# First-layer message gating moved from VectorE to ScalarE as per-tile scaled copies, with a new gate semaphore

A Trainium2 kernel in raw Bass, reviewed for correctness before it was run.

## The reference

~~~python
import numpy as np
import jax
import jax.numpy as jnp
def _softmax(x, axis=-1):
    return jax.nn.softmax(x, axis=axis)
def _gelu(x):
    return jax.nn.gelu(x, approximate=True)
def _silu(x):
    return jax.nn.silu(x)
def _sigmoid(x):
    return jax.nn.sigmoid(x)
def _layernorm(x, axis=-1, eps=1e-05):
    m = jnp.mean(x, axis=axis, keepdims=True)
    v = jnp.var(x, axis=axis, keepdims=True)
    return (x - m) / jnp.sqrt(v + eps)
def _scatter_add(tgt, idx, src, axis=0):
    return tgt.at[idx].add(src)
def _segment_sum(src, seg, n):
    return jax.ops.segment_sum(src, seg, n)
kernel_name = 'mk_gnn_resnorm_d2_gnn_r8_e47116'
def setup_inputs(seed: int=0):
    np.random.seed(seed)
    _w = jnp.asarray
    def _rec_inputs():
        import jax
        import jax.numpy as jnp
        _gk = jax.random.key(seed)
        x = -0.0001006 + 1 * jax.random.normal(jax.random.fold_in(_gk, 1), (6250, 96), jnp.float32)
        src = jax.random.randint(jax.random.fold_in(_gk, 2), (100000,), 0, 6250, jnp.int32)
        dst = jax.random.randint(jax.random.fold_in(_gk, 3), (100000,), 0, 6250, jnp.int32)
        _o = jnp.argsort(dst, stable=True)
        src = src[_o]
        dst = dst[_o]
        edge_attr_32 = 0.000196303 + 1.00016 * jax.random.normal(jax.random.fold_in(_gk, 11), (100000, 32), jnp.float32)
        edge_weight = jax.random.uniform(jax.random.fold_in(_gk, 13), (100000,), jnp.float32, 0.0, 1)
        return (x, src, dst, edge_attr_32, edge_weight)
    x, src, dst, edge_attr_32, edge_weight = _rec_inputs()
    def _L0_gnn_setup():
        import jax, jax.numpy as jnp
        import numpy as np
        N, E = (6250, 100000)
        ND, ED = (96, 32)
        def _gelu(x):
            return jax.nn.gelu(x, approximate=False)
        key = jax.random.key(seed)
        ks = jax.random.split(key, 16)
        s = lambda fan_in: 1.0 / np.sqrt(fan_in)
        inp = {'x': jax.random.normal(ks[0], (N, ND), jnp.float32), 'edge_index': jax.random.randint(ks[1], (2, E), 0, N, jnp.int32), 'edge_attr': jax.random.normal(ks[2], (E, ED), jnp.float32), 'mW1': jax.random.uniform(ks[3], (ND + ED, ND), jnp.float32, -s(ND + ED), s(ND + ED)), 'mb1': jnp.zeros((ND,), jnp.float32), 'mW2': jax.random.uniform(ks[4], (ND, ND), jnp.float32, -s(ND), s(ND)), 'mb2': jnp.zeros((ND,), jnp.float32), 'gW1': jax.random.uniform(ks[5], (ND + ED, ND), jnp.float32, -s(ND + ED), s(ND + ED)), 'gb1': jnp.zeros((ND,), jnp.float32), 'gW2': jax.random.uniform(ks[6], (ND, 1), jnp.float32, -s(ND), s(ND)), 'gb2': jnp.zeros((1,), jnp.float32), 'uW1': jax.random.uniform(ks[7], (2 * ND, ND), jnp.float32, -s(2 * ND), s(2 * ND)), 'ub1': jnp.zeros((ND,), jnp.float32), 'uW2': jax.random.uniform(ks[8], (ND, ND), jnp.float32, -s(ND), s(ND)), 'ub2': jnp.zeros((ND,), jnp.float32), 'ln_g': jnp.ones((ND,), jnp.float32), 'ln_b': jnp.zeros((ND,), jnp.float32)}
        return inp
    _L0_gnn_all = _L0_gnn_setup()
    _L0_gnn_in = {k: v for k, v in _L0_gnn_all.items() if k in ('mW1', 'mb1', 'mW2', 'mb2', 'gW1', 'gb1', 'gW2', 'gb2', 'uW1', 'ub1', 'uW2', 'ub2', 'ln_g', 'ln_b')}
    del _L0_gnn_all
    def _L1_gnn_setup():
        import jax, jax.numpy as jnp
        import numpy as np
        N_NODES = 6250
        N_EDGES = 100000
        D_IN = 96
        D_OUT = 96
        key = jax.random.key(seed)
        k1, k2, k3 = jax.random.split(key, 3)
        x = jax.random.normal(k1, (N_NODES, D_IN), dtype=jnp.float32)
        edge_index = jax.random.randint(k2, (2, N_EDGES), 0, N_NODES, dtype=jnp.int64)
        edge_weight = jnp.ones((N_EDGES,), dtype=jnp.float32)
        W = jax.random.normal(k3, (D_IN, D_OUT), dtype=jnp.float32) * (1.0 / np.sqrt(D_IN))
        b = jnp.zeros((D_OUT,), dtype=jnp.float32)
        return {'x': x, 'edge_index': edge_index, 'edge_weight': edge_weight, 'W': W, 'b': b}
    _L1_gnn_all = _L1_gnn_setup()
    _L1_gnn_in = {k: v for k, v in _L1_gnn_all.items() if k in ('W', 'b')}
    del _L1_gnn_all
    return {'x': x, 'src': src, 'dst': dst, 'edge_attr_32': edge_attr_32, 'edge_weight': edge_weight, 'L0_gnn_mW1': _L0_gnn_in['mW1'], 'L0_gnn_mb1': _L0_gnn_in['mb1'], 'L0_gnn_mW2': _L0_gnn_in['mW2'], 'L0_gnn_mb2': _L0_gnn_in['mb2'], 'L0_gnn_gW1': _L0_gnn_in['gW1'], 'L0_gnn_gb1': _L0_gnn_in['gb1'], 'L0_gnn_gW2': _L0_gnn_in['gW2'], 'L0_gnn_gb2': _L0_gnn_in['gb2'], 'L0_gnn_uW1': _L0_gnn_in['uW1'], 'L0_gnn_ub1': _L0_gnn_in['ub1'], 'L0_gnn_uW2': _L0_gnn_in['uW2'], 'L0_gnn_ub2': _L0_gnn_in['ub2'], 'L0_gnn_ln_g': _L0_gnn_in['ln_g'], 'L0_gnn_ln_b': _L0_gnn_in['ln_b'], 'L1_gnn_W': _L1_gnn_in['W'], 'L1_gnn_b': _L1_gnn_in['b']}
def reference(x, src, dst, edge_attr_32, edge_weight, L0_gnn_mW1, L0_gnn_mb1, L0_gnn_mW2, L0_gnn_mb2, L0_gnn_gW1, L0_gnn_gb1, L0_gnn_gW2, L0_gnn_gb2, L0_gnn_uW1, L0_gnn_ub1, L0_gnn_uW2, L0_gnn_ub2, L0_gnn_ln_g, L0_gnn_ln_b, L1_gnn_W, L1_gnn_b):
    import jax
    import jax.numpy as jnp
    def _L0_gnn_ref(x, edge_index, edge_attr, mW1, mb1, mW2, mb2, gW1, gb1, gW2, gb2, uW1, ub1, uW2, ub2, ln_g, ln_b):
        import jax, jax.numpy as jnp
        import numpy as np
        N, E = (6250, 100000)
        ND, ED = (96, 32)
        def _gelu(x):
            return jax.nn.gelu(x, approximate=False)
        src, dst = (edge_index[0], edge_index[1])
        edge_input = jnp.concatenate([x[src], edge_attr], axis=-1)
        messages = _gelu(edge_input @ mW1 + mb1) @ mW2 + mb2
        gates = jax.nn.sigmoid(_gelu(edge_input @ gW1 + gb1) @ gW2 + gb2)
        aggregated = jax.ops.segment_sum(messages * gates, dst, num_segments=x.shape[0])
        combined = jnp.concatenate([x, aggregated], axis=-1)
        update = _gelu(combined @ uW1 + ub1) @ uW2 + ub2
        h = x + update
        mu = jnp.mean(h, axis=-1, keepdims=True)
        var = jnp.mean(jnp.square(h - mu), axis=-1, keepdims=True)
        return (h - mu) * jax.lax.rsqrt(var + 1e-05) * ln_g + ln_b
    def _L1_gnn_ref(x, edge_index, edge_weight, W, b):
        import jax, jax.numpy as jnp
        import numpy as np
        N_NODES = 6250
        N_EDGES = 100000
        D_IN = 96
        D_OUT = 96
        N = x.shape[0]
        row, col = (edge_index[0], edge_index[1])
        loop = jnp.arange(N, dtype=edge_index.dtype)
        row = jnp.concatenate([row, loop])
        col = jnp.concatenate([col, loop])
        ew = jnp.concatenate([edge_weight, jnp.ones((N,), dtype=edge_weight.dtype)])
        deg = jax.ops.segment_sum(ew, col, num_segments=N)
        dinv = jnp.where(deg > 0, jax.lax.rsqrt(deg), 0.0)
        norm = dinv[row] * ew * dinv[col]
        h = x @ W
        msg = h[row] * norm[:, None]
        out = jax.ops.segment_sum(msg, col, num_segments=N)
        return out + b
    edge_index = jnp.stack([src, dst])
    x = _layernorm(x + _L0_gnn_ref(x, edge_index, edge_attr_32, L0_gnn_mW1, L0_gnn_mb1, L0_gnn_mW2, L0_gnn_mb2, L0_gnn_gW1, L0_gnn_gb1, L0_gnn_gW2, L0_gnn_gb2, L0_gnn_uW1, L0_gnn_ub1, L0_gnn_uW2, L0_gnn_ub2, L0_gnn_ln_g, L0_gnn_ln_b), axis=-1)
    x = _layernorm(x + _L1_gnn_ref(x, edge_index, edge_weight, L1_gnn_W, L1_gnn_b), axis=-1)
    return x
_drawn_inputs = setup_inputs
def setup_inputs(seed=0):
    import zlib
    import numpy as np
    out = dict(_drawn_inputs(seed))
    spreads = {'L0_gnn_mb1': (0.0, 0.428),
     'L0_gnn_mb2': (0.0, 0.1),
     'L0_gnn_gb1': (0.0, 2.0),
     'L0_gnn_ub1': (0.0, 0.314),
     'L0_gnn_ub2': (0.0, 0.1),
     'L0_gnn_ln_g': (1.0, 0.2),
     'L0_gnn_ln_b': (0.0, 0.1),
     'L1_gnn_b': (0.0, 0.1)}
    factors = {'edge_attr_32': 3.863, 'L0_gnn_gW1': 8.0, 'L0_gnn_gW2': 8.0}
    for name, (base, spread) in spreads.items():
        noise = np.random.default_rng([zlib.crc32(name.encode()), seed]).standard_normal(out[name].shape)
        drawn = base * np.exp(spread * noise) if base else spread * noise
        out[name] = jnp.asarray(drawn.astype(out[name].dtype))
    for name, factor in factors.items():
        out[name] = (out[name] * factor).astype(out[name].dtype)
    return out
~~~

## The kernel before

This version passed the check below.

Parts that the change does not touch are left out, as marked.

~~~python
import concourse.bass as bass
from concourse import mybir
from contextlib import ExitStack
P = 128
N, E = 6250, 100000
ND, ED = 96, 32
TG = 8
GE = TG * P
TURNS = -(-E // (2 * GE))
NG = 2 * TURNS
NT = NG * TG
NB = -(-N // P)
NP = NB * P
W = 72
NW = -(-NP // W)
AW = NP + 2 * W
VC = ND + 2
HC = 2 * ND
SLOTS = 8
ROUNDS = NG // SLOTS
LEFT = NG % SLOTS
LAG = 2
LAST = 4
REST = NT - -(-E // P)
WD = 10
HH = -(-NB // 2)
HW = HH * WD
TW = TG * WD
EARLY = (3, 5, 7, 9)
RUNS = ((0, 1), (10, 1), (12, 7), (20, 3), (24, 1), (26, 1), (28, 1), (30, 1), (32, 1), (34, 1), (36, 1),
# ... lines 31 to 33 left out
DENSE = [g for first, n in RUNS for g in range(first, first + n)]
PAIRS = (1, 1) + 22 * (2,) + (1, 1)
NTURN = len(PAIRS)
BUFFER = (0, 2, 1)
NU = len(BUFFER)
UNITS = [sorted(range(sum(PAIRS[0:q]), sum(PAIRS[0:q + 1])), key=lambda d: BUFFER[d % NU]) for q in range(NTURN)]
NE = len(EARLY)
DONE_B = 39
LATE_B = NB - DONE_B
LATE_C = LATE_B * WD
GATHERED = list(EARLY) + [g for g in range(NG) if g not in DENSE and g not in EARLY]
CELL_AT = 2
BATCHES = NG - CELL_AT
MADE = 4
TWOS = MADE // 2 * BATCHES
READY = 2
SPILLS = [len(range(r, TWOS, READY)) for r in range(READY)]
CELLS = 2 * HW
EARLY_IN = {1: (0, 1), 3: (2, 3)}
EARLY_TURN = list(EARLY_IN)
TAKES = (0, 1, 4) + 21 * (2,) + (1, 2)
HOTS = 6
TURN_AFTER, PLACE_AFTER, SUMS_AFTER = (5, 3), (11, 7), 32
MAX_TURN = 6
TAIL = 3
LATE_TILES = 2
WCH = 26
CHUNK = 7
CHUNKS = NB // CHUNK
CHUNK_AT = [max(1, 2 * CHUNK * c - 2) for c in range(CHUNKS)]
EPS = 1e-5
ROOT_SEED = float(0x5F3759DF)
# ... lines 66 to 90 left out
def gnn_kernel(nc, t, out):
    fp32, i32, bf16 = mybir.dt.float32, mybir.dt.int32, mybir.dt.bfloat16
    ALU = mybir.AluOpType
    ACT = mybir.ActivationFunctionType
    AX = mybir.AxisListType.X
    ds = bass.ds
    x1s_table = nc.dram_tensor("x1s_table", [NP, ND], fp32, kind="Internal").ap()
    x1s_early = nc.dram_tensor("x1s_early", [(DONE_B + 1) * P, ND], fp32, kind="Internal").ap()
    b_table = nc.dram_tensor("b_table", [len(DENSE) * P, TG * CELLS], fp32, kind="Internal").ap()
    ctx = ExitStack()
    with ctx:
        def sb(name, shape, dt=fp32):
            return ctx.enter_context(nc.sbuf_tensor(name, shape, dt))
        def sem(name):
            return ctx.enter_context(nc.semaphore(name))
# ... lines 106 to 108 left out
        RING = 2 * MADE
        CELLS_AT = RING * 3 * P // 2
        READY_AT = CELLS_AT + RING * CELLS // 2
        EARLY_B = 2 * TG * LATE_C
        EARLY_LOW = EARLY_B + 2 * LATE_B * TW
        PAST_EARLY = EARLY_LOW + 2 * TG * P
# ... lines 115 to 143 left out
        UNIT = TG * CELLS
        EDGES = 2 * (GE + TG * HC + TG * VC)
# ... lines 146 to 162 left out
        feat = [edges_1[:, GE * u:GE * (u + 1)] for u in range(2)]
        hid = [edges_1[:, HID0 + TG * HC * u:HID0 + TG * HC * (u + 1)].rearrange("p (k c) -> p k c", k=TG) for u in range(2)]
        vals = [edges_1[:, VALS0 + TG * VC * u:VALS0 + TG * VC * (u + 1)].rearrange("p (k c) -> p k c", k=TG) for u in range(2)]
        unit_b = [large[:, UNIT * i:UNIT * (i + 1)] for i in BUFFER]
        stored_b = large[:, 0:NU * UNIT].rearrange("p (u h k x) -> p u h k x", u=NU, h=2, k=TG)
# ... lines 168 to 177 left out
        logit = [sb(f"logit{u}", [P, TG]) for u in range(2)]
        squash = [sb(f"squash{u}", [P, TG]) for u in range(2)]
        prod = sb("prod", [P, TG, ND])
        hot_ring = hot + [prod[:, :, 0:W]] + [a[:, 0:TG * W].rearrange("p (k w) -> p k w", k=TG)
# ... lines 182 to 194 left out
        w_part = sb("w_part", [P, NT, 3], bf16)
        far_rel = sb("far_rel", [P, TG])
        far_hot = shared[:, 3520:3520 + TG * W].rearrange("p (k w) -> p k w", k=TG)
        agg_t = sb("agg_t", [ND, 2 * P])
        h = sb("h", [P, LAST, ND])
        h_g = sb("h_g", [P, LAST, ND])
        h2 = sb("h2", [P, LAST, ND])
        h2_c = sb("h2_c", [P, LAST, ND])
        spare_g, spare_2, spare_c = [a[0:TW, :, :].rearrange("p m c -> p (m c)") for a in (h_g, h2, h2_c)]
        sum_rows = spare_g[:, 0:2 * ND]
        hot_node = spare_g[:, 2 * ND:2 * (ND + W)].rearrange("p (m w) -> p m w", m=2)
        early_rows = spare_2[:, 0:NE * ND].rearrange("p (e c) -> p e c", e=NE)
        early_node = spare_c[:, 0:NE * W].rearrange("p (e w) -> p e w", e=NE)
        xs = sb("xs", [P, ND])
        stats = sb("stats", [P, LAST + 2, 6])
        mv = sb("mv", [P, LAST + 2, 2])
        rin = sb("rin", [P, 2 * LAST + 2])
        root = sb("root", [P, 2 * LAST + 2])
        step = sb("step", [P, 2 * LAST + 2])
        deg = sb("deg", [P, LAST])
        def psum(name):
            return ctx.enter_context(nc.psum_tensor(name, [P, 512], fp32))
        def psum_pair(name):
            return ctx.enter_context(nc.psum_tensor(name, [P, 2, 512], fp32))
        ps_pair = [psum_pair("ps_xt"), psum_pair("ps_hid")]
        ps_xt, ps_hid = [[pair[:, k, :] for k in range(2)] for pair in ps_pair]
        XT, HID = range(2)
        ps_win = psum("ps_win")
        ps_fix = psum("ps_fix")
        ps_bt = psum("ps_bt")
        ps_bn = psum("ps_bn")
        places_ps = ps_fix[:, 0:HW]
        gw2_ps = ps_fix[:, HW:HW + ND]
        gate_ps = [ps_fix[:, HW + ND + TG * u:HW + ND + TG * (u + 1)] for u in range(2)]
        tile_low_ps = [bank[:, 0:NT // 2] for bank in (ps_bt, ps_win)]
        node_ps = ps_bt[0:TW, NT // 2:NT // 2 + NG]
        weight_ps = ps_fix[:, HW:HW + TG * WCH]
        s_win_in = sem("s_win_in")
        s_dst = sem("s_dst")
        s_w1 = sem("s_w1")
        s_wts = sem("s_wts")
        s_nodes = [sem(f"s_nodes{c}") for c in range(CHUNKS)]
        s_const = sem("s_const")
        s_fill = sem("s_fill")
        s_chain = sem("s_chain")
        s_spread = sem("s_spread")
        s_bcast = sem("s_bcast")
        s_steer = sem("s_steer")
        s_spread8 = sem("s_spread8")
        s_bcast8 = sem("s_bcast8")
        s_bias = sem("s_bias")
        s_idx = [sem(f"s_idx{m}") for m in range(2)]
        s_edge = [sem(f"s_edge{u}") for u in range(2)]
        s_rows = [sem(f"s_rows{v}") for v in range(SLOTS)]
        s_xt = sem("s_xt")
        s_feat = sem("s_feat")
        s_pre = sem("s_pre")
        s_gelu = sem("s_gelu")
        s_logit = sem("s_logit")
        s_squash = sem("s_squash")
        s_vals = sem("s_vals")
        s_win = sem("s_win")
        s_acc = sem("s_acc")
        s_far_hot = sem("s_far_hot")
        s_far_win = sem("s_far_win")
        s_wsum = sem("s_wsum")
        s_agg = sem("s_agg")
        s_aggc = sem("s_aggc")
        s_upre = sem("s_upre")
        s_ugelu = sem("s_ugelu")
        s_upd = sem("s_upd")
        s_updr = sem("s_updr")
        s_xs = sem("s_xs")
        s_xst = sem("s_xst")
        s_xstc = sem("s_xstc")
        s_xsw = sem("s_xsw")
        s_rows2 = [sem(f"s_rows2{v}") for v in range(SLOTS)]
        s_hot2 = sem("s_hot2")
        s_win2 = [sem(f"s_win2{u}") for u in range(2)]
        s_acc2 = sem("s_acc2")
        s_win3 = sem("s_win3")
        s_hot_n = sem("s_hot_n")
        s_zero = sem("s_zero")
        s_zeroed = sem("s_zeroed")
        s_early = sem("s_early")
        s_rows_last = sem("s_rows_last")
        s_early_hot = sem("s_early_hot")
        s_early_cells = sem("s_early_cells")
        s_early_out = sem("s_early_out")
        s_early_sums = sem("s_early_sums")
        s_early_rows = sem("s_early_rows")
        s_early_node = sem("s_early_node")
        s_tile_hot = sem("s_tile_hot")
        s_tile_cells = sem("s_tile_cells")
        s_tile_out = sem("s_tile_out")
# ... lines 290 to 303 left out
        def at(eng, place):
            return place if isinstance(place, int) else eng.snap(place)
        def nodes_landed(eng, b, n, every):
            if isinstance(b, int):
                for c in range(CHUNKS):
                    if (every and b == 0) or (not every and CHUNK * c in range(b, b + n)):
                        eng.wait_ge(s_nodes[c], 48)
        def wait(eng, s, count):
            if not isinstance(count, int) or count > 0:
                eng.wait_ge(s, count)
        def run(eng, step1, step2, end1, usual2, even=None, odd=None, block1_a=None, block1_b=None, close1=None, finish1=None,
# ... lines 315 to 318 left out
            def general(step, first, block_a, block_b, close, finish):
# ... lines 320 to 324 left out
                for v in range(LEFT):
                    step(ROUNDS, v, False, None)
                if close is not None:
                    close()
                block_a(0)
                with eng.Fori(1, NB) as b:
                    block_a(b)
                    if block_b is not None:
                        block_b(b - 1)
                if block_b is not None:
                    block_b(NB - 1)
                if finish is not None:
                    finish()
            step1(0, 0, True, None)
# ... lines 339 to 368 left out
        WTS = [(w1[:, 0:ND], t["mW1"]), (w1[:, ND:HC], t["gW1"]),
# ... lines 370 to 382 left out
        def _(sp):
# ... lines 384 to 402 left out
            def load(d, h):
                if d < len(DENSE):
                    half = slice(TG * HW * h, TG * HW * (h + 1))
                    sp.dma_start(unit_b[d % NU][:, half], b_table[P * d:P * (d + 1), half]).then_inc(s_loaded[d % NU][h], 16)
            def outputs(q):
                for first, n, ready, _ in PARTS:
# ... lines 409 to 527 left out
        def _(pe):
# ... lines 529 to 535 left out
            def window(g, u, easy, lhs, rws, acc_sem, win_sem, far_hot_sem, far_win_sem):
# ... lines 537 to 544 left out
                with pe.If(more > 0):
                    done = pe.value_load(steer[0:1, ds(2 * NG + g, 1)], min_val=0, max_val=NW * NG)
                    with pe.Fori(1, more + 1) as w:
                        pe.wait_ge(far_hot_sem, done + w)
                        for k in range(TG):
                            mm = nc.tensor.matmul(ps_win[0:rws, 0:W], lhs[:, k, :], far_hot[:, k, :],
                                                  start=(k == 0), stop=(k == TG - 1))
                        mm.then_inc(far_win_sem, 1)
            def window1(g, u, easy):
                pe.wait_ge(s_vals, g + 1)
                window(g, u, easy, vals[u], VC, s_acc, s_win, s_far_hot, s_far_win)
            def transposes(k, v):
# ... lines 557 to 562 left out
            def step1(k, v, easy, b):
# ... lines 564 to 575 left out
                for half in range(2):
                    if half == 0:
# ... lines 578 to 583 left out
                        pe.wait_ge(s_feat, g + 1)
                    wait(pe, s_gelu, 2 * g + half)
                    for j in range(2):
                        nc.tensor.matmul(ps_hid[j][:, 0:2 * HC], ones_b[:, :], flat(b1_split[:, :, :]), start=True, stop=False)
# ... lines 588 to 759 left out
            def gathered_of(turn):
                for col, g in enumerate(turn):
                    if g not in DENSE:
                        gathered_sums(GATHERED.index(g), PLACE[g], col)
            def usual2():
# ... lines 765 to 785 left out
                gathered_sums(len(GATHERED) - 1, PLACE[GATHERED[-1]], len(TURNS2[-1]) - 1)
                outputs(NTURN - 1)
            run(pe, step1, step2, end1, usual2, even=LAG + 6, odd=LAG, block1_a=block1a, block1_b=lambda b: block1b(b, False),
                close1=close1, block2_a=block2)
        @block.scalar
        def _(act):
            def copy_rows(g, u):
                act.wait_ge(s_xt, g + 1)
                nc.scalar.activation(feat[u][0:ND, :].rearrange("p (m c) -> p m c", m=2), ps_pair[0][0:ND, :, :], ACT.Copy).then_inc(s_feat, 1)
            def step1(k, v, easy, b):
                g, u = SLOTS * k + v, v % 2
                if isinstance(g, int) and g == 0:
                    copy_rows(0, 0)
                wait(act, s_vals, g - 1)
                beside = spaced([] if b is None else [None, lambda: block1b(b)] if u == 0 else
                                [lambda: copy_sums(b, 1), None, lambda: upd_gelu(b, 1)])
                building = easy and g >= CELL_AT
                n = g - CELL_AT if building else None
                if building:
                    two_copy(2 * n, XT)
                for half in range(2):
                    act.wait_ge(s_pre, 2 * g + half + 1)
                    nc.scalar.activation(flat(hid[u][:, 4 * half:4 * half + 4, :]).rearrange("p (j c) -> p j c", j=2),
                                         ps_pair[1][:, :, 0:2 * HC], ACT.Gelu).then_inc(s_gelu, 1)
                    if half == 0 and not (isinstance(g, int) and g == NG - 1):
                        copy_rows(g + 1, 1 - u)
                    if half == (0 if isinstance(g, int) and g == NG - 1 else u) and not (isinstance(g, int) and g == 0):
                        squash1(g - 1, 1 - u)
                    for also in beside[2 * half:2 * half + 2]:
                        if also is not None:
                            also()
                if building:
                    two_copy(2 * n + 1, HID)
                if not (isinstance(g, int) and g >= NG - 2):
                    act.dma_start(feat[u][ND:P, :], edge_view[:, ds(g + 2, 1), :].rearrange("p o c -> p (o c)")).then_inc(s_edge[u], 16)
            def squash1(g, u):
                act.wait_ge(s_logit, g + 1)
                nc.scalar.activation(squash[u][:, :], logit[u][:, :], ACT.Tanh, bias=half_gb2[:, :], scale=0.5).then_inc(s_squash, 1)
            def copy_sums(b, n):
                wait(act, s_upd, b)
                act.wait_ge(s_agg, b + n)
                nc.scalar.activation(agg_t[:, 0:P * n], ps_bt[0:ND, 0:P * n], ACT.Copy).then_inc(s_aggc, n)
                nc.scalar.activation(upd_t[ND:VC, 0:P * n], acc1[ND:VC, ds(P * b, P * n)], ACT.Copy).then_inc(s_wsum, n)
            def upd_gelu(b, n):
                act.wait_ge(s_upre, b + n)
                nc.scalar.activation(upd_t[0:ND, 0:P * n], ps_bt[0:ND, P * n:2 * P * n], ACT.Gelu).then_inc(s_ugelu, n)
            def block1a(b):
                copy_sums(b, 1)
                upd_gelu(b, 1)
            def two_copy(i, pair):
                act.wait_ge(s_tile_cells, i + 1)
                if i == 0:
                    act.wait_ge(s_zeroed, 16)
                wait(act, s_stored[i % READY], 16 * (i // READY))
                nc.scalar.activation(ready_b[i % READY].rearrange("p (h m x) -> p m h x", h=2, m=2),
                                     ps_pair[pair][:, :, 0:CELLS].rearrange("p m (h x) -> p m h x", h=2), ACT.Copy).then_inc(s_tile_out, 1)
            def close1():
                squash1(NG - 1, 1)
            def end1():
                squash1(NG - 1, 1)
                copy_sums(NB - 2, 2)
                upd_gelu(NB - 2, 2)
                for b in (NB - 2 * LAST, NB - LAST):
                    for m in range(0, LAST, 2):
                        act.wait_ge(s_xs, b + m + 1)
                        act.dma_start(x1s_view[:, b + m, :], x_nat[:, b + m, :]).then_inc(s_xsw, 16)
                    act.wait_ge(s_xst, b + LAST)
                    nc.scalar.activation(acc1[0:ND, P * b:P * (b + LAST)], ps_bt[0:ND, 0:P * LAST], ACT.Copy).then_inc(s_xstc, LAST)
            def block1b(b, easy=True):
                b = at(act, b)
                act.wait_ge(s_xs, b + 1)
                act.dma_start(x1s_view[:, ds(b, 1), :], x_nat[:, ds(b, 1), :] if easy else xs[:, :].rearrange("p (o c) -> p o c", o=1)).then_inc(s_xsw, 16)
                act.wait_ge(s_xst, b + 1)
                nc.scalar.activation(acc1[0:ND, ds(P * b, P)], ps_bt[0:ND, 2 * P:3 * P], ACT.Copy).then_inc(s_xstc, 1)
            def step2(k, v, easy, b):
                pass
            def block2(b, added, n=1):
                act.wait_ge(s_acc2, added)
                wait(act, s_fin, b)
                nc.scalar.activation(agg_t[:, 0:P * n], acc1[0:ND, ds(P * b, P * n)], ACT.Copy).then_inc(s_sum2, n)
            def block2b(b):
                b = at(act, b)
                act.wait_ge(s_y, b + 1)
                act.dma_start(out_view[:, ds(b, 1), :], y[:, 0:1, :]).then_inc(s_out, 16)
            def last_outputs():
                for m in range(1, TAIL, 2):
                    act.wait_ge(s_y, NB - TAIL + m + 1)
                    act.dma_start(out_view[:, NB - TAIL + m, :], h[:, m, :]).then_inc(s_out, 16)
            def turned(q):
                act.wait_ge(s_turned, q + 1)
                wait(act, s_win3, PLACE[TURNS2[q - 1][-1]] + 1 if q else 0)
                n = ND * len(UNITS[q])
                nc.scalar.activation(sum_rows[:, 0:n], ps_bt[0:TW, 0:n], ACT.Copy).then_inc(s_rowsumc, 1)
            def dense2(q):
                if q > 0:
                    turned(q - 1)
                act.wait_ge(s_rowsum, q + 1)
                nc.scalar.activation(sum_cols[:, 0:TW * len(UNITS[q])], raw_sums(q), ACT.Copy).then_inc(s_raw, 1)
            def early_part(es):
                for e in es:
                    act.wait_ge(s_early_cells, 2 * e + 2)
                    wait(act, s_early_sums, e - 1)
                    for m in range(2):
                        half = ps_hid[m][:, 0:TG // 2 * LATE_C].rearrange("p (k c j) -> p c k j", k=TG // 2, j=WD)
                        made = early_b[e % 2].rearrange("p (c m k j) -> p c m k j", m=2, k=TG // 2, j=WD)[:, :, m, :, :]
                        done = nc.scalar.activation(made, half, ACT.Copy)
                    done.then_inc(s_early_out, 1)
                act.wait_ge(s_early_sums, es[-1] + 1)
                nc.scalar.activation(early_rows[:, es[0]:es[-1] + 1, :],
                                     ps_hid[0][0:TW, 0:2 * ND].rearrange("p (e c) -> p e c", c=ND),
                                     ACT.Copy).then_inc(s_early_rows, 1)
            def usual2():
                for q in range(NTURN):
# ... lines 899 to 907 left out
        def _(dve):
# ... lines 909 to 935 left out
            nc.vector.tensor_copy(uw2[:, ND:ND + 1], ident[0:VC + 1, VC - 1:VC]).then_inc(s_fill, 1)
            nc.vector.tensor_reduce(over[:, :], lies[:, :], AX, ALU.add)
            link(nc.vector.tensor_tensor(chosen[:, :], chosen[:, :], ident[0:NG, 0:NG], ALU.mult))
            nc.vector.tensor_reduce(is_dense[:, :], chosen[:, :], AX, ALU.add)
            nc.vector.tensor_copy(places_ps, iota_i[:, :])
            nc.vector.tensor_copy(due[:, :], due_i[:, :])
# ... lines 942 to 948 left out
            nc.vector.scalar_tensor_tensor(spread[:, 3 * NG:3 * NG + 1], over[:, :], is_dense[:, :], spread[:, 3 * NG:3 * NG + 1],
                                           ALU.mult, ALU.add)
            nc.vector.tensor_scalar(spread[:, 2 * NG:3 * NG], before[0:NG, :], extra[:, :], None, ALU.mult).then_inc(s_spread, 1)
            nc.vector.tensor_tensor(spread8[:, :, :], ident[0:NG, 0:NG].rearrange("p (g o) -> p g o", o=1).to_broadcast([NG, NG, TG]),
                                    lo8[:, :].rearrange("p (o k) -> p o k", o=1).to_broadcast([NG, NG, TG]), ALU.mult)
            nc.vector.scalar_tensor_tensor(node8[:, :, :], lo8[:, :].rearrange("p (k o) -> p k o", o=1).to_broadcast([NG, TG, WD]),
                                           lo[:, :], places_ps[0:NG, 0:WD].rearrange("p (o w) -> p o w", o=1).to_broadcast([NG, TG, WD]),
                                           ALU.subtract, ALU.add).then_inc(s_spread8, 1)
            dve.wait_ge(s_bcast, 1)
            nc.vector.tensor_copy(steer[0:1, :], ps_bn[0:1, 0:3 * NG + 1])
# ... lines 959 to 978 left out
            nc.vector.tensor_copy(gw2_ps, gw2[:, :])
            link(nc.vector.tensor_scalar(half_gb2[:, :], gb2[:, :], 0.5, None, ALU.mult))
            nc.vector.memset(step[:, 1:2], 0.0).then_inc(s_steer, 1)
            nc.vector.memset(acc1[:, :], 0.0)
            def column(ap):
                return ap.rearrange("p (k o) -> p k o", o=1)
            dve.wait_ge(s_idx[0], 16)
# ... lines 986 to 1000 left out
            nc.vector.tensor_copy(src_early[:, :].rearrange("p (e k) -> p e k", k=TG), of_early(low8))
            nc.vector.scalar_tensor_tensor(cell[:, :, 0:1], column(high8), float(WD), column(rel8), ALU.mult, ALU.add)
            for k in range(3):
                nc.vector.drain()
                nc.vector.tensor_copy(w_part[:, :, k:k + 1], column(w_rest))
                if k < 2:
                    nc.vector.drain()
                    nc.vector.tensor_copy(column(w_hi), w_part[:, :, k:k + 1])
                    nc.vector.drain()
                    nc.vector.tensor_tensor(w_rest, w_rest, w_hi, ALU.subtract)
            nc.vector.tensor_scalar(cell[:, :, 1:2], cell[:, :, 0:1], float(-HW), None, ALU.add)
            nc.vector.tensor_scalar(cell_early[:, :].rearrange("p (e k) -> p e k", k=TG),
                                    of_early(cell[:, :, 0:1].rearrange("p t o -> p (t o)")), float(-DONE_B * WD), None, ALU.add).then_inc(s_bcast8, 1)
            def over_window(ap):
                return ap.rearrange("p (k o) -> p k o", o=1).to_broadcast([P, TG, W])
            def one_hot(place, rel):
                return nc.vector.tensor_tensor(
                    place[:, :, :], over_window(rel),
                    places_ps[:, 0:W].rearrange("p (o w) -> p o w", o=1).to_broadcast([P, TG, W]), ALU.is_equal)
            def weigh_hot(place, g, easy):
                if easy:
                    by = weight_ps[:, TG * (g % WCH):TG * (g % WCH + 1)]
                else:
                    by = weight[:, ds(TG * g, TG)]
                return nc.vector.tensor_tensor(place[:, :, :], place[:, :, :], over_window(by), ALU.mult)
            def take_window(acc, rws, g, u, easy, win_sem, win_count, acc_sem, far_hot_sem, far_win_sem, weigh):
                first_node = dve.value_load(steer[0:1, ds(g, 1)], min_val=0, max_val=NP - 1)
                nc.vector.drain()
                dve.wait_ge(win_sem, win_count)
                added = nc.vector.tensor_tensor(acc[0:rws, ds(first_node, W)], acc[0:rws, ds(first_node, W)],
                                                ps_win[0:rws, 0:W], ALU.add)
                if easy:
                    added.then_inc(acc_sem, 1)
                    return
                more = dve.value_load(steer[0:1, ds(NG + g, 1)], min_val=0, max_val=NW - 1)
                with dve.If(more > 0):
                    done = dve.value_load(steer[0:1, ds(2 * NG + g, 1)], min_val=0, max_val=NW * NG)
                    with dve.Fori(1, more + 1) as w:
                        nc.vector.drain()
                        nc.vector.tensor_scalar(far_rel[:, :], dst_rel[:, ds(TG * g, TG)], win_off[:, ds(w, 1)], None,
                                                ALU.subtract)
                        nc.vector.drain()
                        if weigh:
                            one_hot(far_hot, far_rel[:, :])
                            nc.vector.drain()
                            weigh_hot(far_hot, g, False).then_inc(far_hot_sem, 1)
                        else:
                            one_hot(far_hot, far_rel[:, :]).then_inc(far_hot_sem, 1)
                        dve.wait_ge(far_win_sem, done + w)
                        node = nc.s_assert_within(dve.snap(first_node + w * W), 0, AW - W)
                        nc.vector.tensor_tensor(acc[0:rws, ds(node, W)], acc[0:rws, ds(node, W)],
                                                ps_win[0:rws, 0:W], ALU.add)
                nc.vector.drain()
                nc.vector.memset(far_rel[:, 0:1], 0.0).then_inc(acc_sem, 1)
            def rsqrt(n):
                v, r, s = rin[:, 0:n], root[:, 0:n], step[:, 0:n]
                nc.vector.drain()
                nc.vector.tensor_scalar(r.bitcast(i32), v.bitcast(i32), -0.5, ROOT_SEED, ALU.mult, ALU.add)
                for _ in range(3):
                    nc.vector.drain()
                    nc.vector.scalar_tensor_tensor(s, r, -0.5, r, ALU.mult, ALU.mult)
                    nc.vector.drain()
                    nc.vector.tensor_tensor(s, s, v, ALU.mult)
                    nc.vector.drain()
                    nc.vector.scalar_tensor_tensor(r, s, 1.5, r, ALU.add, ALU.mult)
                nc.vector.drain()
            def window1(g, u, easy):
                take_window(acc1, VC, g, u, easy, s_win, g + 1, s_acc, s_far_hot, s_far_win, False)
            def gate1(g, u):
                dve.wait_ge(s_squash, g + 1)
                nc.vector.tensor_scalar(gate_ps[u], squash[u][:, :], 0.5, 0.5, ALU.mult, ALU.add)
                nc.vector.drain()
                nc.vector.tensor_copy(vals[u][:, :, ND:ND + 1], column(gate_ps[u]))
                nc.vector.tensor_tensor(vals[u][:, :, 0:ND], hid[u][:, :, 0:ND],
                                        column(gate_ps[u]).to_broadcast([P, TG, ND]), ALU.mult).then_inc(s_vals, 1)
            def step1(k, v, easy, b):
                g, u = SLOTS * k + v, v % 2
                if u == 0 and not (isinstance(g, int) and g == 0):
                    gate1(g - 1, 1)
                if not (isinstance(g, int) and g < 2):
                    window1(g - 2, u, easy)
                one_hot(hot[u], dst_rel[:, ds(TG * g, TG)])
                nc.vector.tensor_tensor(vals[u][:, :, ND + 1:VC], column(weight[:, ds(TG * g, TG)]),
                                        column(places_ps[:, 0:1]).to_broadcast([P, TG, 1]), ALU.add)
                if u == 1:
                    gate1(g - 1, 0)
                if b is not None:
                    pair1(b)
                if easy and g + 1 == CELL_AT:
                    tile_hots(0)
                dve.wait_ge(s_gelu, 2 * g + 2)
                nc.vector.tensor_tensor(prod[:, :, :], hid[u][:, :, ND:HC],
                                        gw2_ps.rearrange("p (o c) -> p o c", o=1).to_broadcast([P, TG, ND]), ALU.mult)
                nc.vector.drain()
                nc.vector.tensor_reduce(logit[u][:, :], prod[:, :, :], AX, ALU.add).then_inc(s_logit, 1)
                if easy and CELL_AT < g + 2 < NG:
                    tile_hots(g + 2 - CELL_AT)
            def place_hots(g, ks, place):
                shape = [P, 2 * len(ks), HW]
                cells = cell[:, TG * g + ks[0]:TG * g + ks[-1] + 1, :].rearrange("p k (h o) -> p (k h) o", o=1)
                return nc.vector.tensor_tensor(place, cells.to_broadcast(shape),
                                               places_ps.rearrange("p (o w) -> p o w", o=1).to_broadcast(shape), ALU.is_equal)
            def hots(g, ks, low, place):
                t0 = TG * g
                wide = places_ps[:, 0:P].rearrange("p (o c) -> p o c", o=1).to_broadcast([P, 3, P])
                for i, k in enumerate(ks):
                    nc.vector.scalar_tensor_tensor(low[:, i, :, :], wide, src_low[:, t0 + k:t0 + k + 1],
                                                   column(w_part[:, t0 + k, :]).to_broadcast([P, 3, P]), ALU.is_equal, ALU.mult)
                return place_hots(g, ks, place)
            def early_hots(e, m):
# ... lines 1111 to 1113 left out
                for k in ks:
                    nc.vector.tensor_scalar(early_low[e % 2][:, k, :], places_ps[:, 0:P], src_early[:, TG * e + k:TG * e + k + 1],
                                            weight[:, t0 + k:t0 + k + 1], ALU.is_equal, ALU.mult)
                shape = [P, TG // 2, LATE_C]
                nc.vector.tensor_tensor(early_place[e % 2][:, ks[0]:ks[-1] + 1, :], column(cell_early[:, TG * e + ks[0]:TG * e + ks[-1] + 1]).to_broadcast(shape),
                                        places_ps[:, 0:LATE_C].rearrange("p (o w) -> p o w", o=1).to_broadcast(shape),
                                        ALU.is_equal).then_inc(s_early_hot, 1)
            def early_nodes():
# ... lines 1122 to 1142 left out
            def block1_sums(firsts, seconds, easy):
# ... lines 1144 to 1148 left out
                if n_a:
                    these = ds(firsts[0], n_a)
                    nodes_landed(dve, firsts[0], n_a, not easy)
                    dve.wait_ge(s_upd, firsts[-1] + 1)
                    slot = (firsts[0] - (NB - LAST)) % LAST if easy else 0
                    sums = ps_bn[:, VC * slot:VC * (slot + n_a)].rearrange("p (m c) -> p m c", c=VC)
                    nc.vector.tensor_tensor(h[:, 0:n_a, :], x_nat[:, these, :], sums[:, :, 0:ND], ALU.add)
                    nc.vector.tensor_scalar(column(deg[:, 0:n_a]), sums[:, :, ND:ND + 1], 1.0, 0.0, ALU.add, ALU.is_gt)
                    nc.vector.tensor_scalar(column(rin[:, n:n + n_a]), sums[:, :, ND:ND + 1], 1.0, 1e-30, ALU.add,
                                            ALU.max).then_inc(s_updr, n_a)
                    nc.vector.tensor_tensor(x1b[:, these, :], x_nat[:, these, :],
                                            ln_b[:, :].rearrange("p (o c) -> p o c", o=1).to_broadcast([P, n_a, ND]), ALU.add)
                nc.vector.drain()
                for m in range(n_a):
# ... lines 1163 to 1166 left out
                nc.vector.drain()
                nc.vector.tensor_scalar(column(rin[:, 0:n]), mv[:, 0:n, 1:2], EPS, None, ALU.add)
                for m in range(n_a):
                    nc.vector.scalar_tensor_tensor(h_g[:, m, :], h[:, m, :], mv[:, m, 0:1], ln_g[:, :], ALU.subtract, ALU.mult)
                for m in range(n_b):
                    nc.vector.tensor_scalar(h2_c[:, m, :], h2[:, m, :], mv[:, n_a + m, 0:1], None, ALU.subtract)
            def block1_rows(firsts, seconds, easy):
# ... lines 1174 to 1176 left out
                for m, b in enumerate(seconds):
# ... lines 1178 to 1181 left out
                    nc.vector.tensor_scalar(row(x_nat, b) if easy else xs[:, :], h2_c[:, m, :], root_b, dinv[:, ds(b, 1)], ALU.mult,
                                            ALU.mult).then_inc(s_xs, 1)
                for m, b in enumerate(seconds):
                    root_b = root[:, n_a + m:n_a + m + 1]
# ... lines 1186 to 1232 left out
            def usual2():
                dve.wait_ge(s_zeroed, 16)
                for q, turn in enumerate(TURNS2):
# ... lines 1236 to 1261 left out
                    for col, g in enumerate(turn):
# ... lines 1263 to 1271 left out
                        sums = last_sums() if g == GATHERED[-1] else ps_win[0:ND, W * col:W * (col + 1)]
                        nc.vector.tensor_tensor(acc1[0:ND, ds(node, W)], acc1[0:ND, ds(node, W)], sums, ALU.add).then_inc(s_acc2, 1)
                for b, n, ready, _ in PARTS:
                    if ready == NTURN - 1:
# ... lines 1276 to 1279 left out
            def block2_sum(blocks):
                n = len(blocks)
                nc.vector.drain()
                for m, b in enumerate(blocks):
                    if m == 0:
                        dve.wait_ge(s_fin, blocks[-1] + 1)
                    nc.vector.scalar_tensor_tensor(h[:, m, :], ps_bn[:, VC * m:VC * m + ND], dinv[:, ds(b, 1)],
                                                   x1b[:, ds(b, 1), :].rearrange("p o c -> p (o c)"),
                                                   ALU.mult, ALU.add).then_inc(s_finr, 1)
            def block2_norm(blocks):
                n = len(blocks)
# ... lines 1291 to 1303 left out
                for m in range(n):
                    nc.vector.tensor_scalar(made[:, m, :], h[:, m, :], mv[:, m, 0:1], root[:, m:m + 1], ALU.subtract,
                                            ALU.mult).then_inc(s_y, 1)
            run(dve, step1, step2, end1, usual2, even=LAG + 1, block1_a=lambda b: block1a(b, False), close1=close1, finish1=finish1,
                block2_a=lambda b: block2([b]), close2=close2)
N_CONST = 8
IDX_FIRST = 2 * TG
def kernel(**inputs):
# ... lines 1312 to 1316 left out
    EPAD = NT * P
# ... lines 1318 to 1344 left out
    t = {k[3:]: nc.dram_tensor(k, v.shape, mb.dt.from_np(v.dtype), kind="ExternalInput").ap() for k, v in arrays.items()}
    out = nc.dram_tensor("out_nodes", (NP, ND), mb.dt.float32, kind="ExternalOutput").ap()
# ... lines 1347 to 1350 left out
~~~

## The change

The change takes the wide multiply of messages by gates off VectorE in the first layer's edge loop. VectorE now makes only the gate column, 0.5·tanh + 0.5, straight into column ND of `vals`, and raises `s_gate`. ScalarE then writes the gated messages as eight Copy activations per group, each with a per-partition `scale` taken from that column, and raises `s_vals` itself. The PSUM staging `gate_ps` and the drain and copy around it go away.

~~~diff
--- before.py
+++ after.py
@@ -224,9 +224,8 @@
         ps_bt = psum("ps_bt")
         ps_bn = psum("ps_bn")
         places_ps = ps_fix[:, 0:HW]
         gw2_ps = ps_fix[:, HW:HW + ND]
-        gate_ps = [ps_fix[:, HW + ND + TG * u:HW + ND + TG * (u + 1)] for u in range(2)]
         tile_low_ps = [bank[:, 0:NT // 2] for bank in (ps_bt, ps_win)]
         node_ps = ps_bt[0:TW, NT // 2:NT // 2 + NG]
         weight_ps = ps_fix[:, HW:HW + TG * WCH]
         s_win_in = sem("s_win_in")
@@ -252,8 +251,9 @@
         s_gelu = sem("s_gelu")
         s_logit = sem("s_logit")
         s_squash = sem("s_squash")
         s_vals = sem("s_vals")
+        s_gate = sem("s_gate")
         s_win = sem("s_win")
         s_acc = sem("s_acc")
         s_far_hot = sem("s_far_hot")
         s_far_win = sem("s_far_win")
@@ -815,13 +815,20 @@
                         if also is not None:
                             also()
                 if building:
                     two_copy(2 * n + 1, HID)
+                    if half == u and not (isinstance(g, int) and g == 0):
+                        gated(g - 1, 1 - u)
                 if not (isinstance(g, int) and g >= NG - 2):
                     act.dma_start(feat[u][ND:P, :], edge_view[:, ds(g + 2, 1), :].rearrange("p o c -> p (o c)")).then_inc(s_edge[u], 16)
             def squash1(g, u):
                 act.wait_ge(s_logit, g + 1)
                 nc.scalar.activation(squash[u][:, :], logit[u][:, :], ACT.Tanh, bias=half_gb2[:, :], scale=0.5).then_inc(s_squash, 1)
+            def gated(g, u):
+                act.wait_ge(s_gate, g + 1)
+                for k in range(TG):
+                    done = nc.scalar.activation(vals[u][:, k, 0:ND], hid[u][:, k, 0:ND], ACT.Copy, scale=vals[u][:, k, ND:ND + 1])
+                done.then_inc(s_vals, 1)
             def copy_sums(b, n):
                 wait(act, s_upd, b)
                 act.wait_ge(s_agg, b + n)
                 nc.scalar.activation(agg_t[:, 0:P * n], ps_bt[0:ND, 0:P * n], ACT.Copy).then_inc(s_aggc, n)
@@ -840,10 +847,12 @@
                 nc.scalar.activation(ready_b[i % READY].rearrange("p (h m x) -> p m h x", h=2, m=2),
                                      ps_pair[pair][:, :, 0:CELLS].rearrange("p m (h x) -> p m h x", h=2), ACT.Copy).then_inc(s_tile_out, 1)
             def close1():
                 squash1(NG - 1, 1)
+                gated(NG - 1, 1)
             def end1():
                 squash1(NG - 1, 1)
+                gated(NG - 1, 1)
                 copy_sums(NB - 2, 2)
                 upd_gelu(NB - 2, 2)
                 for b in (NB - 2 * LAST, NB - LAST):
                     for m in range(0, LAST, 2):
@@ -1067,13 +1076,9 @@
             def window1(g, u, easy):
                 take_window(acc1, VC, g, u, easy, s_win, g + 1, s_acc, s_far_hot, s_far_win, False)
             def gate1(g, u):
                 dve.wait_ge(s_squash, g + 1)
-                nc.vector.tensor_scalar(gate_ps[u], squash[u][:, :], 0.5, 0.5, ALU.mult, ALU.add)
-                nc.vector.drain()
-                nc.vector.tensor_copy(vals[u][:, :, ND:ND + 1], column(gate_ps[u]))
-                nc.vector.tensor_tensor(vals[u][:, :, 0:ND], hid[u][:, :, 0:ND],
-                                        column(gate_ps[u]).to_broadcast([P, TG, ND]), ALU.mult).then_inc(s_vals, 1)
+                nc.vector.tensor_scalar(vals[u][:, :, ND:ND + 1], column(squash[u][:, :]), 0.5, 0.5, ALU.mult, ALU.add).then_inc(s_gate, 1)
             def step1(k, v, easy, b):
                 g, u = SLOTS * k + v, v % 2
                 if u == 0 and not (isinstance(g, int) and g == 0):
                     gate1(g - 1, 1)
~~~

## The check

The check is the build for the chip, then a run in the instruction-level simulator with its race detector on. The run must end, and the outputs must be finite and agree with the reference within bounds. The ways it can end:

A. it passes
B. a data race: two accesses to the same memory (SBUF, PSUM or DRAM) that nothing orders, a PSUM bank conflict among them
C. a semaphore race: a wait that different increments can meet, or an increment or clear that is not ordered with a wait and can change what the wait sees
D. deadlock or hang: instructions wait on each other for ever, whether the build finds the cycle, the simulator stops, or the run times out
E. NaN or inf turns up in an output or on the way
F. wrong values: finite, but they differ from the reference by more than the check allows
G. a read of memory that was never written or still holds another tile's data, or an access out of bounds
H. the build refuses the kernel: no space, an operand or instruction that the hardware rules do not allow, or a check of the builder such as low-precision accumulation
I. the chip stops the program with an error

## The review, before the run

**Who raises `s_vals` now.** In the code shown, `gate1` on VectorE was its only producer. `gate1` now ends in `.then_inc(s_gate, 1)`, and `gated` on ScalarE does `done.then_inc(s_vals, 1)`. Everything that waits on `s_vals` therefore depends on how often `gated` is called. NG = 2·ceil(100000/2048) = 98, so 98 increments are needed, the g-th in time for its waiters.

**Where `gated` is called.** In ScalarE's `step1` the new lines are indented under `if building:`, after the `for half in range(2)` loop has ended. At that point `half` is always 1, so `if half == u` means `u == 1`. `building` is `easy and g >= CELL_AT`, with CELL_AT = 2. The call is therefore made only for odd g from 3 to 97, which covers groups 2, 4, …, 96. `end1` adds group 97. That is 48 + 1 = 49 increments, not 98. Group 0 would need the call at g = 1, where `building` is false. Odd groups below 97 would need it at even g, where `half == u` is false. On the general path `building` is always false, so only `close1` calls it.

**Trip by trip, usual path.**
- ScalarE g = 0: `copy_rows(0, 0)`, Gelu, `copy_rows(1, 1)`, Gelu, and the edge load for group 2. No gating is due.
- ScalarE g = 1: `wait(act, s_vals, 0)` is skipped. Gelu twice; `squash1(0, 0)` comes at half 1 and raises `s_squash` to 1. `building` is false, so `gated(0, 0)` is not issued.
- VectorE g = 1: `gate1(0, 0)` passes `s_squash` ≥ 1, writes the gate column and sets `s_gate` to 1. Nothing consumes it.
- ScalarE g = 2: `wait(act, s_vals, g - 1)` becomes `wait_ge(s_vals, 1)`. `s_vals` is 0, and only ScalarE could raise it, later in its own in-order stream. It stops here.
- VectorE g = 2: `gate1(1, 1)` waits for `s_squash` ≥ 2, which ScalarE would raise in the half it cannot reach.
- TensorE: `window1` for group 0 does `pe.wait_ge(s_vals, g + 1)`, that is 1, and never passes.

No outside agent breaks the cycle; queued DMAs only run dry. The general path stops at the same wait.

**Could something fail earlier?** The only new access before the stop is VectorE's write of `vals[0][:, :, ND:ND + 1]` from `squash[0]`. It is ordered by `dve.wait_ge(s_squash, g + 1)`, and nothing has read group 0's `vals` yet. No new PSUM access appears, and removing `gate_ps` only takes one away.

**Checked and sound.**
- Shapes: `column(squash[u])` is [P, TG, 1], matching the gate column. `gated` copies [P, ND] with a [P, 1] scale, a form ScalarE takes as a pointer operand.
- Ordering inside `gated`: `act.wait_ge(s_gate, g + 1)` puts the column before its use as a scale. The increment sits on the last of eight in-order activations.
- Numerics: scaling by the same fp32 gate gives the same product as before.
- Semaphores: one more stays below the 256 on the core, of which some are reserved.
- `gate_ps` has no other use in the code shown; a use in an omitted line would break the build, which is unlikely.

**Least trusted place.** The indentation of `if half == u …: gated(g - 1, 1 - u)`. Inside the half loop, after `squash1`, it would run once for every g ≥ 1: at half 0 for even g and half 1 for odd g. The counts would then close at 97 + 1 = 98.

Chances: A 2%, B 1%, C 1%, D 93%, E 0.5%, F 0.5%, G 0.5%, H 1%, I 0.5%.
Forecast: D

## The result

The version deadlocked.

~~~text
DeadlockException: Deadlock detected!
simulate(): machine quiescent with 6 timeline(s) still parked — deadlock:
  core 0 I-1138: parked on SemWait { wait: SyncWait { sync_type: semaphore, id: 132, ant_name: Some("s_xt"), wait_mode: sem_ge_imm, wait_value: Some(4), wait_reg: None }, receive_overhead_ns: 8 }
  core 0 I-17835: parked on SemWait { wait: SyncWait { sync_type: semaphore, id: 138, ant_name: Some("s_vals"), wait_mode: sem_ge_imm, wait_value: Some(1), wait_reg: None }, receive_overhead_ns: 4 }
  core 0 I-20981: parked on SemWait { wait: SyncWait { sync_type: semaphore, id: 137, ant_name: Some("s_squash"), wait_mode: sem_ge_imm, wait_value: Some(2), wait_reg: None }, receive_overhead_ns: 7 }
  core 0 I-20983: parked on DeviceAcquire { device: Engine { engine: DVE, component: WAIT_STAGE }, role: OTHER, parts: DeviceParts { mask: 65535, mode: 0 } }
  core 0 I-7103: parked on SemWait { wait: SyncWait { sync_type: semaphore, id: 181, ant_name: Some("s_tile_out"), wait_mode: sem_ge_imm, wait_value: Some(1), wait_reg: None }, receive_overhead_ns: 12 }
  core 0 I-93: parked on SemWait { wait: SyncWait { sync_type: semaphore, id: 181, ant_name: Some("s_tile_out"), wait_mode: sem_ge_imm, wait_value: Some(1), wait_reg: None }, receive_overhead_ns: 0 }
  Core 0: ACT waits for an instruction of its own.
  The program has branches, so an instruction said to be still to come may never run.
  Core 0: ACT is stuck at I-17835 (EventSemaphore, just before kernel.py:847): s_vals (Sem138) is 0 and must be >= 1. ACT I-17871 (Activation, kernel.py:829) would add 1, but comes 23 instructions after this wait, on the same engine; 49 more instructions would add to it.
  Core 0: SP is stuck at I-93 (DMACopy, kernel.py:423): s_tile_out (Sem181) is 0 and must be >= 1. ACT I-17836 (Activation, kernel.py:847) would add 1, but comes 1 instruction after I-17835, where ACT is stuck; 191 more instructions would add to it.
  Core 0: PL is stuck at I-1138 (RegisterMove, just before kernel.py:475): s_xt (Sem132) is 3 and must be >= 4. PE I-7111 (Matmult, kernel.py:561) would add 1, but comes 8 instructions after I-7103, where PE is stuck; 110 more instructions would add to it.
  Core 0: DVE is stuck at I-20981 (TensorScalarPtr, kernel.py:1080): s_squash (Sem137) is 1 and must be >= 2. ACT I-17842 (Activation, kernel.py:825) would add 1, but comes 4 instructions after I-17835, where ACT is stuck; 114 more instructions would add to it.
[cut]
~~~

## The repair

A later version passed the same check. Against the failing version:

~~~diff
--- before.py
+++ after.py
@@ -808,22 +808,22 @@
                     nc.scalar.activation(flat(hid[u][:, 4 * half:4 * half + 4, :]).rearrange("p (j c) -> p j c", j=2),
                                          ps_pair[1][:, :, 0:2 * HC], ACT.Gelu).then_inc(s_gelu, 1)
                     if half == 0 and not (isinstance(g, int) and g == NG - 1):
                         copy_rows(g + 1, 1 - u)
                     if half == (0 if isinstance(g, int) and g == NG - 1 else u) and not (isinstance(g, int) and g == 0):
                         squash1(g - 1, 1 - u)
                     for also in beside[2 * half:2 * half + 2]:
                         if also is not None:
                             also()
+                    if half == u and not (isinstance(g, int) and g == 0):
+                        gated(g - 1, 1 - u)
                 if building:
                     two_copy(2 * n + 1, HID)
-                    if half == u and not (isinstance(g, int) and g == 0):
-                        gated(g - 1, 1 - u)
                 if not (isinstance(g, int) and g >= NG - 2):
                     act.dma_start(feat[u][ND:P, :], edge_view[:, ds(g + 2, 1), :].rearrange("p o c -> p (o c)")).then_inc(s_edge[u], 16)
             def squash1(g, u):
                 act.wait_ge(s_logit, g + 1)
                 nc.scalar.activation(squash[u][:, :], logit[u][:, :], ACT.Tanh, bias=half_gb2[:, :], scale=0.5).then_inc(s_squash, 1)
             def gated(g, u):
                 act.wait_ge(s_gate, g + 1)
                 for k in range(TG):
                     done = nc.scalar.activation(vals[u][:, k, 0:ND], hid[u][:, k, 0:ND], ACT.Copy, scale=vals[u][:, k, ND:ND + 1])
~~~

## Why

**The fault.** The change makes `gated` on ScalarE the only producer of `s_vals` in the code shown. VectorE's `gate1` now ends in `.then_inc(s_gate, 1)`. The new call sits below `two_copy(2 * n + 1, HID)`, under `if building:` and after `for half in range(2)` has finished. Python leaves `half` at 1 there, so `if half == u` holds only for odd g. `building` also requires g ≥ 2 (CELL_AT).

The call is therefore made for g = 3, 5, …, 97, which is 48 times. `end1` adds one on the usual path, giving 49 increments where 98 groups need one each. `close1` on the general path is one more instruction in the program, 50 in all. The tool counts the same: I-17871 plus "49 more instructions would add to it".

**Code order on ScalarE.** `step1` begins with `wait(act, s_vals, g - 1)`.

- At g = 0 and g = 1 the count is not positive, so `wait` emits nothing.
- At g = 1 `squash1(0, 0)` runs, but `gated(0, 0)` is not issued.
- At g = 2 the wait asks for `s_vals` ≥ 1. This is I-17835, directly before the Activation of `two_copy` at line 847.

Counting the printed code from there gives the `two_copy` Activation, the Gelu of half 0, `copy_rows`, and then the Tanh of `squash1(1, 1)`. The tool says that Tanh, I-17842, comes 4 instructions after the wait, which agrees.

The nearest increment of `s_vals`, I-17871 (line 829, in `gated`), comes 23 instructions after the wait on the same engine. By the conditions above it belongs to g = 3. The waiter stands before the holder in one in-order stream, hence "ACT waits for an instruction of its own."

**The other engines are victims.**

- VectorE has passed `gate1(0, 0)`, with `s_squash` at 1. At g = 2 it waits in `gate1(1, 1)` for 2, which I-17842 would supply.
- SP (I-93) and TensorE (I-7103) wait for `s_tile_out` ≥ 1, which I-17836 would supply, one instruction after the stuck wait.
- GpSimd waits for `s_xt` ≥ 4, which TensorE would supply 8 instructions after I-7103.

**The repair.** It only moves the two lines `if half == u …` and `gated(g - 1, 1 - u)` into the half loop, outside `if building:`, after the `beside` calls. Now `half` takes both values. Even g ≥ 2 calls `gated` at half 0, odd g at half 1, and the general path calls it as well. That is 97 calls plus one from `end1` or `close1`, 98 in all.

Group 0 is gated at g = 1, ahead of the wait at g = 2. In general, group g − 2 is gated in step g − 1, ahead of step g's wait for g − 1.

The partner engine can follow. `squash1(g - 1, 1 - u)` stands earlier in the same half, or at half 0 for g = 97. VectorE's `gate1(g - 1, …)` stands before its `dve.wait_ge(s_gelu, 2 * g + 2)`.

This is a cure. No wait was weakened and the missing groups are really written; the later version passed the same check. No line of the repair is unrelated.

**Not settled.** TensorE's and SP's waits on `s_tile_out` are in lines left out, and the message is cut. Nothing shows the general path being run: the instruction after the stuck wait is the `two_copy` Activation, which only a step with `building` true issues.

## On a chip

Yes, this would hang on a chip as well: ScalarE would wait for an increment that comes later in its own stream. The Trainium skill page "Debugging Trainium Hangs" names unsatisfiable semaphore waits as a cause of kernel hangs, and such a run would end in the execution timeout; the rest follows from the code, and no chip run is shown.

## The review in hindsight

The forecast was right. Two steps decided it. One was reading the indentation: "the new lines are indented under `if building:`, after the `for half in range(2)` loop has ended". The other was carrying it to g = 2, where "`s_vals` is 0, and only ScalarE could raise it, later in its own in-order stream". The run stopped at exactly that wait. The count of 49 on the usual path, plus one in `close1`, equals the tool's 50. The VectorE stop at `s_squash` ≥ 2 was also named correctly, and the repair is the placement the review described.

One bullet was not borne out. The review put TensorE at "`pe.wait_ge(s_vals, g + 1)`, that is 1, and never passes". TensorE was parked on `s_tile_out` instead. That `two_copy(2 * n, XT)` stands behind the stuck wait, and so withholds `s_tile_out`, was visible in the printed ScalarE code. The consumers of that semaphore are in lines left out. The verdict does not depend on it.

## What to carry to other kernels

When a semaphore's producer moves to another engine, count its increments over every trip and compare them with the waits, including the guards on the first and last trips. If the new producer's own stream already waits on that semaphore, check that each increment stands before the wait that needs it, because an in-order engine cannot reach past its own wait. In Python-built kernels, a loop variable used after its loop keeps its last value, so a misplaced indent can silently drop half the trips.
